# A perceiver layer: cross-attention over a long context, then attention tail

A Trainium2 kernel in raw Bass, and a series of changes to it. Each change is traced through the code, then its result is given.

The kernel runs eight cross-attention phases, one per batch element, each of 26 half steps (two head groups for each of 13 key tiles). PE writes scores, ACT exponentiates them into the four-slot `P32`, DVE or Pool puts the bf16 truncation remainder into `Plo`, and PE accumulates both against `Vs` in `acc2`. Meanwhile the keys and values of the next batch are projected through the two banks `pjb`; `schedule()` and `preparation()` give the step lists that PE, ACT and DVE each walk, while SP and Pool run loops of their own. The tail then uses eight PSUM banks as a ring in the order of the list `uses`: `finish` raises `tail_ps`, a reader waits for its index plus one, and `begin` waits for the reader of the use eight places before. All order between engines comes from semaphores counted by hand.

## The inputs

The reference program's inputs, by name, type and shape:

~~~text
x: float32 [8, 64, 256]
ctx_1024: float32 [8, 1601, 256]
L0_xattn_W_kv: float32 [256, 512]
L0_xattn_W_q: float32 [256, 256]
L0_xattn_W_proj: float32 [256, 256]
L0_xattn_b_proj: float32 [256]
L0_attn_Wq: float32 [256, 256]
L0_attn_bq: float32 [256]
L0_attn_Wk: float32 [256, 256]
L0_attn_bk: float32 [256]
L0_attn_Wv: float32 [256, 256]
L0_attn_bv: float32 [256]
L0_attn_Wo: float32 [256, 256]
L0_attn_bo: float32 [256]
L0_attn_layerscale: float32 [256]
L0_ffn_Wg: float32 [256, 1]
L0_ffn_Wq: float32 [256, 256]
L0_ffn_Wk: float32 [256, 256]
L0_ffn_Wv: float32 [256, 256]
L0_ffn_Wo: float32 [256, 256]
~~~

## The kernel

This version passes the check below. Parts that the changes do not touch are left out, as marked.

~~~python
import math
from contextlib import ExitStack
import concourse.bass as bass
from concourse import mybir
import numpy as np
LAG = 3
AHEAD = 4
K_AT = [0, 1, 2, 3]
AHEAD_AT = [23, 24, 25, 25]
A_AT = [6 + k // 2 for k in range(32)]
V_AT = [(3, 3), (4, 4), (5, 5), (5, 5), (6, 6)] + [(k, k + 1) for k in range(7, 23, 2)]
V_FIRST = 6
Q_AT, M_AT, T_AT = 2, 22, 24
CTX_AT = [6, 6, 12, 18]
LATE_FIRST = True
LO_AT = [0, 1, 2, 3, 4, 5, 9, 13, 17, 21, 23, 24, 25]
def schedule(prepare=True, ahead=True):
    chunks = [(mh, c) for mh in range(2) for c in range(4)]
    steps, split = [], []
    def project(s):
        split.append(("D",) + s)
        return [s]
    def rests():
        out, split[:] = list(split), []
        return out
    for i in range(26):
        late = rests()
        units = [("A", u) for u, at in enumerate(A_AT) if at == i] if prepare else []
        steps += [("S", i)] + ([("R", i - 1)] if i > 0 else [])
        if prepare:
            steps += [("Q",)] if i == Q_AT else []
            steps += [("M",)] if i == M_AT else []
            for k, at in enumerate(K_AT):
                if at == i:
                    steps += project(("K",) + chunks[AHEAD + k] + (False,))
            if LATE_FIRST:
                steps += late
                late = []
            for kt, at in enumerate(V_AT):
                if i in at:
                    steps += [("W", kt)] if at[0] == i else []
                    if at[1] == i:
                        steps += late + project(("V", kt))
                        late = []
            steps += units[:len(units) // 2]
        steps += late
        for k, at in enumerate(AHEAD_AT):
            if ahead and at == i:
                steps += project(("K",) + chunks[k] + (True,))
        if i >= LAG:
            steps.append(("P", i - LAG))
        steps += units[len(units) // 2:]
        if prepare:
            steps += [("T",)] if i == T_AT else []
    steps.append(("R", 25))
    for i in range(26 - LAG, 26):
        steps += [("P", i)] + rests()
    steps.append(("E",))
    return steps
def preparation():
    chunks = [(mh, c) for mh in range(2) for c in range(4)]
    steps, late = [("G", 0), ("G", 1)], []
    for s in [("K",) + c + (False,) for c in chunks] + [("V", v) for v in range(V_FIRST)]:
        steps += ([("W", s[1])] if s[0] == "V" else []) + [s] + late
        late = [("D",) + s]
    steps += late + [("Q",)]
    more = [m for v in range(V_FIRST, 13) for m in (("W", v), ("V", v), ("D", "V", v))]
    more += [m for c in chunks[:AHEAD] for m in (("K",) + c + (True,), ("D", "K") + c + (True,))]
    for u in range(32):
        steps.append(("A", u))
        steps += more[len(more) * u // 32:len(more) * (u + 1) // 32]
    return steps + [("M",), ("T",)]
def perceiver_layer(nc, x, ctxT, w_kv, w_q, w_proj, vecs, w_attn, w_ffn, consts, ms_rows, out):
    f32, f16, bf16 = mybir.dt.float32, mybir.dt.float16, mybir.dt.bfloat16
    ALU, ACT, AX = mybir.AluOpType, mybir.ActivationFunctionType, mybir.AxisListType
    B, NQ, D = 8, 64, 256
    NK = ctxT.shape[3]
    H, DH = 16, 16
    HP = H // 2
    KT = -(-NK // 128)
    HALVES = 2 * KT
    EDGE = [0, 401, 801, 1201, 1601]
    UW = 401
    G_SP = 3
    UNITS = 4 * HP
    PJ_USES = 8 + KT
    NT = 4
    WS = 64.0
    MS = 4096.0
    EXP_SCALE = DH ** -0.5 / (WS * WS)
    EXP_SHIFT = 8.0
    DVE_LO = LO_AT
    POOL_LO = HALVES - len(DVE_LO)
    KD = 12
    EPS = 1e-5
    def knum(kt):
        return min(128, NK - 128 * kt)
    ctx = ExitStack()
    with ctx:
        def sb(name, shape, dt=f32):
            return ctx.enter_context(nc.sbuf_tensor(name, shape, dt))
        def sem(name):
            return ctx.enter_context(nc.semaphore(name))
# ... lines 104 to 119 left out
        CN = sb("consts_sb", [128, consts.shape[1]])
# ... lines 121 to 144 left out
        wf = sb("w_ffn_sb", [128, 2, 4 * D])
        def words(buf, at, shape):
            if len(buf.shape) > 2:
                names = " ".join("abc"[:len(buf.shape) - 1])
                flat = buf[(slice(None),) * len(buf.shape)].rearrange(f"p {names} -> p ({names})")
            else:
                flat = buf[:, :]
            if buf.dtype != f32:
                flat = flat.bitcast(f32)
            v = flat[:, at:at + math.prod(shape)]
            if len(shape) == 2:
                return v.rearrange("p (a b) -> p a b", a=shape[0])
            if len(shape) == 3:
                return v.rearrange("p (a b c) -> p a b c", a=shape[0], b=shape[1])
            if len(shape) == 4:
                return v.rearrange("p (a b c d) -> p a b c d", a=shape[0], b=shape[1], c=shape[2])
            return v
# ... lines 162 to 167 left out
        OT = words(KsF[0], 0, [2, B, NQ])
# ... lines 169 to 171 left out
        x2 = words(KsF[0], 4096, [NT, D])
        x1b = words(KsF[0], 5120, [NT, D])
        qk = words(KsF[1], 0, [NT, 2 * D])
        qkn = words(KsF[1], 2048, [NT, 2 * D])
        kT = words(KsF[1], 4096, [2, NT * 128])
        qT = words(KsF[1], 5120, [2, NT * 128])
        v2 = words(ctx32[0], 0, [NT, D])
        oT = words(ctx32[0], 1024, [2, NT * 128])
        q3T = words(ctx32[0], 2048, [2, NT * 128])
        sg = words(ctx32[1], 0, [NT, NQ])
        aT = words(ctx32[1], 256, [NT, 128])
        o3T = words(ctx32[1], 1280, [2, NT * 128])
        cmp1 = words(ctx32[1], 2304, [NT, NQ])
        cmp2 = words(ctx32[1], 2560, [NT, NQ])
        negm = words(ctx32[1], 2816, [NT, NQ])
        gsm = words(ctx32[1], 3072, [8, NT])
        diag = words(ctx32[1], 768, [NT, NQ])
        kblk = [words(KsF[1], 0, [8, NT * 128]), Qall[:, :, :, :].rearrange("p g h n -> p (g h n)").bitcast(f32)
                .rearrange("p (h n) -> p h n", h=8)]
# ... lines 191 to 197 left out
              .rearrange("p (g n) -> p g n", g=8) for b in range(B)]
        max3x = [sb(f"max3_{t}", [128, H]) for t in range(NT)]
        vlo3 = sb("vlo3", [128, 4, 32])
        o3s = sb("o3s", [128, 4, 32])
        o3r = sb("o3r", [128, 4, 2])
        o3 = words(KsF[1], 4096, [NT, D])
        res = x1
        uses = ["ot0", "ot1"] + [f"x1_{t}" for t in range(NT)] + ["xT0", "xT1"]
        uses += [f"{m}_{t}" for t in range(NT) for m in ("qk", "v")] + ["qT0", "qT1", "kT0", "kT1", "s2", "oT0", "oT1"]
        uses += [f"x2_{t}" for t in range(NT)] + ["yT0", "yT1", "q3_0", "q3_1", "gate", "k3_0", "k3_1", "sel"]
        uses += [f"v3_{b}" for b in range(B)]
        ffn_order = [("s", 0), ("s", 1), ("s", 2), ("s", 3), ("t", 0), ("t", 1), ("p", 0), ("t", 2), ("p", 1),
                     ("t", 3), ("p", 2), ("p", 3)]
        for what, t in ffn_order:
            uses += [f"{dict(s='s3', t='pT', p='pv')[what]}_{t}_{c}" for c in (0, 1)]
        uses += ["zT0", "zT1"] + [f"out_{t}" for t in range(NT)]
        def reader(name):
            stem, _, rest = name.partition("_")
            n = [int(r) for r in rest.split("_")] if rest else []
            at = {"x1": lambda: (x1_ready, n[0] + 1), "xT1": lambda: (xT_dve, 1), "yT1": lambda: (xT_dve, 2),
                  "v": lambda: (v2_ready, n[0] + 1), "qT1": lambda: (qkT_dve, 1), "kT1": lambda: (qkT_dve, 2),
                  "s2": lambda: (sg_ready, 2), "oT1": lambda: (oT_dve, 1), "x2": lambda: (x2_ready, n[0] + 1),
                  "gate": lambda: (diag_ready, 2), "v3": lambda: (v3_ready, 2 * n[0] + 2),
                  "sel": lambda: (negm_ready, 1), "s3": lambda: (s3_max, n[0] + 1),
                  "pT": lambda: (pT_ready, 2 * n[0] + n[1] + 1), "pv": lambda: (o3_ready, 2 * n[0] + n[1] + 1)}
            if stem in at:
                return at[stem]()
            if name == "k3_0":
                return kblk_act, 8
            if name == "k3_1":
                return kblk_dve, 8
            own = [u for u in uses if uses.index(u) % 8 == uses.index(name) % 8 and u in plain]
            return bank_free[uses.index(name) % 8], own.index(name) + 1
        plain = ["ot0", "ot1", "xT0", "yT0", "qT0", "kT0", "oT0", "q3_0", "q3_1", "zT0"] + [f"qk_{t}" for t in range(NT)]
        def done_by(stem, k):
            return reader(f"{stem}{k}")
        def use_bank(name):
            return ring[uses.index(name) % 8]
        bank = [ctx.enter_context(nc.psum_tensor(f"bank{i}", [128, 512], f32)) for i in range(2)]
        acc2 = ctx.enter_context(nc.psum_tensor("acc_banks", [128, 2, 512], f32))
        ab2 = ctx.enter_context(nc.psum_tensor("max_banks", [128, 2, 512], f32))
        pjb = [ctx.enter_context(nc.psum_tensor(f"pj{i}", [128, 512], f32)) for i in range(2)]
# ... lines 240 to 261 left out
        xT_act, xT_dve, qkn_ready, v2_ready = sem("xT_act"), sem("xT_dve"), sem("qkn_ready"), sem("v2_ready")
        qkT_act, qkT_dve, sg_ready, aT_ready = sem("qkT_act"), sem("qkT_dve"), sem("sg_ready"), sem("aT_ready")
        aT_zero, oT_act, oT_dve, x2_ready = sem("aT_zero"), sem("oT_act"), sem("oT_dve"), sem("x2_ready")
        logit_ready, ge_ready, diag_ready = sem("logit_ready"), sem("ge_ready"), sem("diag_ready")
        q3_ready, kblk_act, kblk_dve = sem("q3_ready"), sem("kblk_act"), sem("kblk_dve")
        v3hi_ready, v3_ready, v3_ones = sem("v3hi_ready"), sem("v3_ready"), sem("v3_ones")
        s3_max, s3_sub, p3_ready = sem("s3_max"), sem("s3_sub"), sem("p3_ready")
        pT_ready, pTlo_ready, vlo3_ready, o3_ready = sem("pT_ready"), sem("pTlo_ready"), sem("vlo3_ready"), sem("o3_ready")
        zT_act, zT_dve, res_ready, stored = sem("zT_act"), sem("zT_dve"), sem("res_ready"), sem("stored")
        dve_step, negm_ready = sem("dve_step"), sem("negm_ready")
        steady, first = schedule(), preparation()
        before_last, last_phase = schedule(ahead=False), schedule(prepare=False, ahead=False)
        def walk(engine, step):
            def run(steps, b, n, j):
                for s in steps:
                    ahead = s[-1] is True
                    step(s[:4] if s[0] == "D" else s[:3], b, n + 1 if ahead else n, j, j if ahead else 1 - j)
            run(first, -1, 0, 1)
            with engine.Fori(0, 3) as t:
                for j in range(2):
                    run(steady, 2 * t + j, 2 * t + j + 1, j)
            run(before_last, 6, 7, 0)
            run(last_phase, 7, None, 1)
        pj_order = [q[:3] for q in first if q[0] in ("K", "V") and q[-1] is not True]
        def pj_of(s, n, nb):
            idx = pj_order.index(s)
            return PJ_USES * n + idx, pjb[(PJ_USES * nb + idx) % 2]
        def probs_rest(eng, b, i, j, done):
            kn, g = knum(i // 2), (HALVES * j + i) % 4
            eng.wait_ge(exp_done, HALVES * b + i + 3)
            eng.tensor_tensor(out=Plo[0:kn, g, :], in0=P32[0:kn, g, :],
                              in1=P32[0:kn, g, :].bitcast(bf16)[:, 1::2], op=ALU.subtract).then_inc(done, 1)
        def query_rows(eng, g, done):
            eng.wait_ge(ql_ready, 2 * (g // 4) + 2)
            part = slice(32 * (g % 4), 32 * (g % 4) + 32)
            for row, src in ((0, q_hi), (32, q_hi), (64, q_lo)):
                eng.dma_start(Qall[row:row + 32, g, :, :], src[part, g // 4, :, :]).then_inc(done, 16)
        block = ctx.enter_context(nc.Block())
        @block.sync
        def _(sp):
            sp.dma_start(x_sb[:, :, :], x.rearrange("(t p) d -> p t d", p=128)).then_inc(ld_x, 16)
            sp.dma_start(CN[:, :], consts).then_inc(ld_const, 16)
            sp.dma_start(wkv32[:, :, :], w_kv.rearrange("(c p) n -> p c n", p=128)).then_inc(ld_wkv, 16)
            sp.dma_start(ctx32[0][:, :, :], ctxT[0].rearrange("c p k -> p c k")).then_inc(ctx_ld[0], 16)
            sp.dma_start(ctx32[1][:, :, :], ctxT[1].rearrange("c p k -> p c k")).then_inc(ctx_ld[1], 16)
            def key_operand(b, n, nb, mh):
                sp.wait_ge(pj_free, PJ_USES * n + pj_order.index(("K", mh, 3)) + 3)
                for g in range(4):
                    part = slice(32 * g, 32 * g + 32)
                    for row, src in ((0, Kh), (32, Kl), (64, Kh)):
                        sp.dma_start(Ks[nb][row:row + 32, 4 * mh + g, :],
                                     src[part, mh, :]).then_inc(ks_ready[mh], 16)
            def phase(b, n, nb, load):
                if load:
                    source = sp.snap(b + 2)
                    sp.wait_ge(pj_ready, PJ_USES * (b + 1))
                    sp.dma_start(ctx32[1 - nb][:, :, :],
                                 ctxT[bass.ds(source, 1)].rearrange("o c p k -> p (o c) k")).then_inc(ctx_ld[1 - nb], 16)
                for mh in range(2):
                    key_operand(b, n, nb, mh)
# ... lines 322 to 324 left out
            phase(-1, 0, 0, False)
            sp.wait_ge(q_sp, 48 * G_SP)
            sp.wait_ge(q_pool, 48 * (HP - G_SP))
            sp.dma_start(KsF[1][96:98, :], ms_rows).then_inc(ms_ready, 16)
            sp.dma_start(vec[:, :, :], vecs).then_inc(ld_vec, 16)
            sp.dma_start(w_projs[:, :, :], w_proj.rearrange("h p n -> p h n")).then_inc(ld_tw, 16)
            sp.dma_start(wa[:, :, :], w_attn.rearrange("(c p) n -> p c n", p=128)).then_inc(ld_tw, 16)
            sp.dma_start(wf[:, :, :], w_ffn.rearrange("(c p) n -> p c n", p=128)).then_inc(ld_tw, 16)
            with sp.Fori(0, 3) as t:
                for j in range(2):
# ... lines 335 to 342 left out
        def _(pool):
            for i in range(2):
                pool.memset(Vs[i][:, :, :, 32:33], WS).then_inc(fills, 1)
            pool.memset(epsc[:, :], EPS).then_inc(fills, 1)
            pool.memset(half[:, :], -0.5).then_inc(fills, 1)
            pool.wait_ge(fills, 4)
            pool.wait_ge(ln_step, 3)
            pool.tensor_tensor(out=rstd[:, 0:NT], in0=rstd[:, 0:NT], in1=half[:, 0:NT], op=ALU.pow).then_inc(ln_rstd, 1)
            pool.wait_ge(ctx_ld[0], 16)
            pool.tensor_tensor(out=ctx_lo[0][:, 1, :], in0=ctx32[0][:, 1, :],
                               in1=ctx32[0][:, 1, :].bitcast(bf16)[:, 1::2], op=ALU.subtract).then_inc(clo_ready, 2)
            for g in range(G_SP, HP):
                query_rows(pool, g, q_pool)
            pool.wait_ge(ctx_ld[1], 16)
            for c in range(2):
                pool.tensor_tensor(out=ctx_lo[1][:, c, :], in0=ctx32[1][:, c, :],
                                   in1=ctx32[1][:, c, :].bitcast(bf16)[:, 1::2], op=ALU.subtract).then_inc(clo_ready, 2)
            def phase(b, j, load):
                pieces = [(c, a) for c in range(2) for a in (0, 1)] if load else []
                for i in range(HALVES):
                    for _ in range(CTX_AT.count(i) if pieces else 0):
                        if len(pieces) == 4:
                            pool.wait_ge(ctx_ld[j], 8 * b + 32 if j == 0 else 8 * b + 24)
                        c, a = pieces.pop(0)
                        cols = slice(EDGE[2 * a], EDGE[2 * a + 2])
                        pool.tensor_tensor(out=ctx_lo[j][:, c, cols], in0=ctx32[j][:, c, cols],
                                           in1=ctx32[j][:, c, :].bitcast(bf16)[:, 2 * cols.start + 1:2 * cols.stop:2],
                                           op=ALU.subtract).then_inc(clo_ready, 1)
                    if i not in DVE_LO:
                        probs_rest(pool, b, i, j, lo_pool)
            with pool.Fori(0, 3) as t:
                for j in range(2):
                    phase(2 * t + j, j, True)
            phase(6, 0, False)
            phase(7, 1, False)
            pool.wait_ge(ld_vec, 16)
            pool.wait_ge(xn_ready, NT)
            for t in range(NT):
                pool.tensor_tensor(out=x_sb[:, t, :], in0=x_sb[:, t, :], in1=b_proj, op=ALU.add).then_inc(xb_ready, 1)
            pool.wait_ge(attn_ready, B)
            pool.memset(aT[:, :, :], 0.0).then_inc(aT_zero, 1)
            for b in range(B):
                pool.tensor_copy(v3[b][:, :, 32:34], hm2.unsqueeze(1).to_broadcast([128, 8, 2])).then_inc(v3_ones, 1)
            pool.tensor_tensor(out=vec[:, 4, :], in0=b_o, in1=lscale, op=ALU.mult).then_inc(x1_free, 1)
            for k, w in enumerate((NT, 2 * NT, NT)):
                pool.wait_ge(ve_ready, k + 1)
                pool.tensor_tensor(out=rstd[:, 0:w], in0=rstd[:, 0:w], in1=half[:, 0:w], op=ALU.pow)\
                    .then_inc(rstd_ready, 1)
                if k == 0:
                    pool.wait_ge(x1_free, 1)
                    pool.wait_ge(x1_ready, NT)
                    for t in range(NT):
                        pool.tensor_tensor(out=x1b[:, t, :], in0=x1[:, t, :], in1=vec[:, 4, :], op=ALU.add)\
                            .then_inc(x1b_ready, 1)
            for t in range(NT):
                pool.wait_ge(s3_max, t + 1)
                pool.tensor_tensor(out=s3[t], in0=s3[t], in1=max3x[t][:, :].unsqueeze(2).to_broadcast([128, H, NQ]),
                                   op=ALU.subtract).then_inc(s3_sub, 1)
        @block.scalar
        def _(act):
            act.dma_start(wq32[:, :, :], w_q.rearrange("(c p) n -> p c n", p=128)).then_inc(ld_wq, 16)
            act.sem_inc(exp_done, 2)
            act.wait_ge(ld_const, 16)
            act.activation(ident16[:, :], ident, ACT.Copy).then_inc(id16_ready, 1)
# ... lines 407 to 411 left out
            def step(s, b, n, j, nb):
                if s[0] == "S":
                    i = s[1]
                    kn, g = knum(i // 2), (HALVES * j + i) % 4
                    act.wait_ge(st_ready, HALVES * b + i + 1)
                    act.wait_ge(pv_done, HALVES * b + i + 1)
                    act.activation(P32[0:kn, g, :], bank[i % 2][0:kn, :], ACT.Exp, bias=EXP_SHIFT,
                                   scale=EXP_SCALE).then_inc(exp_done, 1)
                elif s[0] == "G":
                    mh = s[1]
                    act.wait_ge(q_ps, mh + 1)
                    for h2 in range(2):
                        act.activation(q_hi[:, mh, h2, :], ring[mh], ACT.Copy, scale=qmask[:, h2:h2 + 1])\
                            .then_inc(qh_ready, 1)
                elif s[0] == "K":
                    mh, c = s[1:]
                    p, pj = pj_of(s, n, nb)
                    if (mh, c) == (0, 0) and not (isinstance(n, int) and n == 0):
                        for half_of_heads in range(2):
                            act.wait_ge(ks_ready[half_of_heads], 16 * KD * n)
                    act.wait_ge(pj_ready, p + 1)
                    act.activation(Kh[:, mh, EDGE[c]:EDGE[c + 1]], pj[:, 0:EDGE[c + 1] - EDGE[c]], ACT.Copy)\
                        .then_inc(hi_done, 1)
                elif s[0] == "V":
                    kt = s[1]
                    p, pj = pj_of(s, n, nb)
                    kn = knum(kt)
                    if kt == 0 and not (isinstance(n, int) and n == 0):
                        act.wait_ge(pv_done, HALVES * b + 4)
                    act.wait_ge(pj_ready, p + 1)
                    act.activation(Vs[nb][0:kn, kt, :, 0:32],
                                   pj[0:kn, 0:D].rearrange("p (g n) -> p g n", g=HP), ACT.Copy)\
                        .then_inc(hi_done, 1)
                elif s[0] == "Q":
                    if not (isinstance(n, int) and n == 0):
                        act.wait_ge(st_ready, HALVES * b + 1)
                    else:
                        act.wait_ge(q_sp, 48 * G_SP)
                        act.wait_ge(q_pool, 48 * (HP - G_SP))
                    act.activation(Qcur[nb][0:96, :, :, :], Qall[0:96, :, :, bass.ds(n * NQ, NQ)], ACT.Copy)\
                        .then_inc(qcur_ready, 1)
                elif s[0] == "T":
                    act.wait_ge(mt_ready, n + 1)
                    act.activation(Qcur[nb][96:98, :, :, :].rearrange("p g h q -> p (g h q)"),
                                   ab2[96:98, :, :].rearrange("p a n -> p (a n)"), ACT.Copy)\
                        .then_inc(m_rows, 1)
                elif s[0] == "E":
                    act.wait_ge(pv_done, HALVES * (b + 1) + 4)
                    act.activation(vlo_part[:, :, :].rearrange("p (a g) n -> p a g n", a=2),
                                   acc2[:, :, 0:260].rearrange("p a (g n) -> p a g n", g=4)[:, :, :, 33:65],
                                   ACT.Copy).then_inc(vlo_copied, 1)
            walk(act, step)
            def taken(name):
                act.wait_ge(tail_ps, uses.index(name) + 1)
            def gone(ins, name):
                return ins.then_inc(bank_free[uses.index(name) % 8], 1)
            for k in range(2):
                taken(f"ot{k}")
# ... lines 470 to 477 left out
            for b2 in range(2):
                rows = slice(64 * b2, 64 * b2 + 64)
                last = act.activation(sg[rows, :, :],
                                      use_bank("s2")[rows, :].rearrange("p (t s) -> p t s", t=NT)[:, :, rows],
                                      ACT.Exp, scale=-1.0 / 16.0, bias=math.log(NQ)).then_inc(sg_ready, 1)
            taken("oT0")
            gone(act.activation(oT[:, 0, :], use_bank("oT0"), ACT.Copy), "oT0")
# ... lines 485 to 502 left out
            for what, t in ffn_order:
                if what == "s":
                    act.wait_ge(s3_sub, t + 1)
                    act.activation(s3[t], s3[t], ACT.Exp, scale=DH ** -0.5).then_inc(p3_ready, 1)
                elif what == "t":
                    for c in range(2):
# ... lines 509 to 523 left out
        def _(dve):
# ... lines 525 to 542 left out
                                  ALU.subtract, ALU.mult).then_inc(xn_ready, 1)
            dve.wait_ge(wh_ready, 1)
            dve.scalar_tensor_tensor(out=Wkv_lo[:, :, :], in0=wkv32[:, :, :], scalar=WS, in1=Wkv[:, :, :],
                                     op0=ALU.mult, op1=ALU.subtract).then_inc(wl_ready, 1)
            dve.wait_ge(ctx_ld[0], 16)
            dve.tensor_tensor(out=ctx_lo[0][:, 0, :], in0=ctx32[0][:, 0, :],
                              in1=ctx32[0][:, 0, :].bitcast(bf16)[:, 1::2], op=ALU.subtract).then_inc(clo_ready, 2)
            def step(s, b, n, j, nb):
                if s[0] == "R":
                    if s[1] in DVE_LO:
                        probs_rest(dve, b, s[1], j, lo_dve)
                elif s[0] == "G":
                    mh = s[1]
                    dve.wait_ge(qh_ready, 2 * mh + 2)
                    for h2 in range(2):
                        dve.scalar_tensor_tensor(out=q_lo[:, mh, h2, :], in0=ring[mh], scalar=qmask[:, h2:h2 + 1],
                                                 in1=q_hi[:, mh, h2, :], op0=ALU.mult, op1=ALU.subtract)\
                            .then_inc(ql_ready, 1)
                elif s[0] == "D":
                    s = s[1:]
                    p, pj = pj_of(s, n, nb)
                    dve.wait_ge(hi_done, p + 1)
                    if s[0] == "K":
                        mh, c = s[1:]
                        cols = slice(EDGE[c], EDGE[c + 1])
                        dve.tensor_tensor(out=Kl[:, mh, cols], in0=pj[:, 0:EDGE[c + 1] - EDGE[c]],
                                          in1=Kh[:, mh, cols], op=ALU.subtract).then_inc(pj_free, 1)
                    else:
                        kt, kn = s[1], knum(s[1])
                        V = Vs[nb]
                        dve.tensor_tensor(out=V[0:kn, kt, :, 33:65],
                                          in0=pj[0:kn, 0:D].rearrange("p (g n) -> p g n", g=HP),
                                          in1=V[0:kn, kt, :, 0:32], op=ALU.subtract).then_inc(pj_free, 1)
                elif s[0] == "A":
                    u = s[1]
                    dve.wait_ge(a_ready, UNITS * n + u + 1)
                    dve.tensor_reduce(m2[:, u // 4, u % 4:u % 4 + 1], ab2[:, u % 2, 0:UW], AX.X, ALU.max)\
                        .then_inc(a_free, 1)
                elif s[0] == "M":
                    dve.wait_ge(a_free, UNITS * (n + 1) + 2)
                    dve.tensor_reduce(mneg[:, :], m2[:, :, :], AX.X, ALU.max, negate=True).then_inc(mm_step, 1)
                    dve.wait_ge(mm_step, 2 * n + 1)
                    dve.tensor_scalar(mm[:, :, 0], mneg[:, :], 1.0 / MS, None, ALU.mult).then_inc(mm_step, 1)
                    dve.wait_ge(mm_step, 2 * n + 2)
                    dve.scalar_tensor_tensor(out=mm[:, :, 1], in0=mneg[:, :], scalar=1.0 / MS, in1=mm[:, :, 0],
                                             op0=ALU.mult, op1=ALU.subtract).then_inc(mm_ready, 1)
                elif s[0] == "E":
                    dve.wait_ge(vlo_copied, b + 1)
                    av = acc2[:, :, 0:260].rearrange("p a (g n) -> p a g n", g=4)
                    for h2 in range(2):
                        rows, cols = slice(64 * h2, 64 * h2 + 64), slice(16 * h2, 16 * h2 + 16)
                        dve.tensor_tensor(out=osum[rows, :, :].rearrange("p (a g) n -> p a g n", a=2),
                                          in0=av[rows, :, :, cols],
                                          in1=vlo_part[rows, :, cols].rearrange("p (a g) n -> p a g n", a=2),
                                          op=ALU.add).then_inc(epi_step, 1)
                    dve.reciprocal(rsum[:, :].rearrange("p (a g) -> p a g", a=2), av[:, :, :, 32])\
                        .then_inc(acc_free, 1)
                    dve.wait_ge(acc_free, b + 2)
                    dve.wait_ge(epi_step, 2 * b + 2)
                    dve.tensor_tensor(out=attn_out[:, bass.ds(b, 1), :].rearrange("p o (g n) -> p (o g) n", g=HP),
                                      in0=osum[:, :, :],
                                      in1=rsum[:, :].unsqueeze(2).to_broadcast([128, HP, DH]),
                                      op=ALU.mult).then_inc(attn_ready, 1)
            walk(dve, step)
            chain = [0]
            def link(ins):
                chain[0] += 1
                ins.then_inc(dve_step, 1)
                dve.wait_ge(dve_step, chain[0])
            def taken(name):
                dve.wait_ge(tail_ps, uses.index(name) + 1)
            def gone(ins, name):
                return ins.then_inc(bank_free[uses.index(name) % 8], 1)
            norms = [0]
            def norm(src, w, dst, done, order):
# ... lines 618 to 638 left out
            taken("xT1")
            dve.tensor_copy(xT[:, 1, :], use_bank("xT1")).then_inc(xT_dve, 1)
            def qk_block(k):
                return qk[:, k // 2, D * (k % 2):D * (k % 2) + D]
            def qk_stats(t):
                dve.wait_ge(*reader(f"qk_{t}"))
                for k in (2 * t, 2 * t + 1):
                    ins = dve.bn_stats(stats[:, k, :], qk_block(k))
                return ins
# ... lines 648 to 693 left out
            def rows_of(v):
                return v.unsqueeze(2).to_broadcast([128, NT, NQ])
            def cols_of(m):
                return m.unsqueeze(1).to_broadcast([128, NT, NQ])
            dve.tensor_tensor(out=diag, in0=cols_of(id64), in1=rows_of(gsm[:, 2, :]), op=ALU.mult)\
                .then_inc(diag_ready, 1)
            taken("gate")
            G = use_bank("gate")[:, 0:NT * NQ].rearrange("p (t n) -> p t n", t=NT)
# ... lines 702 to 710 left out
            dve.tensor_tensor(out=diag, in0=cols_of(id64), in1=rows_of(gsm[:, 5, :]), op=ALU.mult)\
                .then_inc(diag_ready, 1)
            taken("k3_1")
            for h in range(8):
# ... lines 715 to 717 left out
            dve.tensor_scalar(negm, use_bank("sel")[:, 0:NT * NQ].rearrange("p (t n) -> p t n", t=NT),
                                   1e30, -1e30, ALU.mult, ALU.add).then_inc(negm_ready, 1)
            dve.wait_ge(negm_ready, 1)
            for b in range(B):
                src = use_bank(f"v3_{b}")[:, 0:D].rearrange("p (g n) -> p g n", g=8)
                dve.wait_ge(v3hi_ready, 2 * b + 2)
                for h2 in range(2):
                    cols = slice(16 * h2, 16 * h2 + 16)
                    dve.scalar_tensor_tensor(out=v3[b][:, :, 34 + 16 * h2:50 + 16 * h2], in0=src[:, :, cols],
                                             scalar=hm2[:, h2:h2 + 1], in1=v3[b][:, :, cols],
                                             op0=ALU.mult, op1=ALU.subtract).then_inc(v3_ready, 1)
            for what, t in ffn_order:
                if what == "s":
                    for c in range(2):
                        taken(f"s3_{t}_{c}")
                        link(dve.tensor_tensor(out=s3[t][:, 8 * c:8 * c + 8, :],
                                               in0=use_bank(f"s3_{t}_{c}").rearrange("p (h n) -> p h n", h=8),
                                               in1=negm[:, t, :].unsqueeze(1).to_broadcast([128, 8, NQ]), op=ALU.add))
                    dve.tensor_reduce(max3x[t][:, :], s3[t], AX.X, ALU.max).then_inc(s3_max, 1)
                elif what == "t":
                    for c in range(2):
# ... lines 739 to 760 left out
        def _(pe):
# ... lines 762 to 771 left out
            def hi(nb, c, a, w):
                return ctx32[nb][:, c, :].bitcast(bf16)[:, 2 * a + 1:2 * (a + w):2]
            def step(s, b, n, j, nb):
                if s[0] == "S":
                    i = s[1]
                    kt, kn = i // 2, knum(i // 2)
                    if i == 0:
                        pe.wait_ge(m_rows, b + 1)
                        pe.wait_ge(ms_ready, 32)
                    pe.wait_ge(exp_done, HALVES * b + i + 1)
                    for q in range(4):
                        g = 4 * (i % 2) + q
                        last = pe.matmul(bank[i % 2][0:kn, 128 * q:128 * q + 128],
                                         Ks[j][0:98, g, 128 * kt:128 * kt + kn],
                                         Qcur[j][0:98, g, :, :].rearrange("p h q -> p (h q)"),
                                         start=True, stop=True)
                    last.then_inc(st_ready, 1)
                elif s[0] == "P":
                    i = s[1]
                    kt, kn, r = i // 2, knum(i // 2), (HALVES * j + i) % 4
                    if i == 0:
                        pe.wait_ge(pj_free, PJ_USES * (b + 1) + 2)
                        pe.wait_ge(acc_free, b + 1)
                    if i in DVE_LO:
                        pe.wait_ge(lo_dve, len(DVE_LO) * b + DVE_LO.index(i) + 1)
                    else:
                        pool_lo = [q for q in range(HALVES) if q not in DVE_LO]
                        pe.wait_ge(lo_pool, len(pool_lo) * b + pool_lo.index(i) + 1)
                    for q in range(4):
                        g = 4 * (i % 2) + q
                        o = acc2[:, i % 2, 65 * q:65 * q + 65]
                        pe.matmul(o, P32[0:kn, r, 128 * q:128 * q + 128].bitcast(bf16)[:, 1::2],
                                  Vs[j][0:kn, kt, g, :], start=(kt == 0 and q == 0), stop=False,
                                  skip_group_check=True)
                        last = pe.matmul(o[:, 0:33], Plo[0:kn, r, 128 * q:128 * q + 128],
                                         Vs[j][0:kn, kt, g, 0:33], start=False, stop=(kt == KT - 1),
                                         skip_group_check=True)
# ... lines 809 to 843 left out
                elif s[0] == "A":
# ... lines 845 to 851 left out
                    pe.matmul(ab2[:, u % 2, 0:UW], Qcur[nb][0:96, g, :, :].rearrange("p h q -> p (h q)"),
                              Ks[nb][0:96, g, a:a + UW], start=True, stop=True).then_inc(a_ready, 1)
                elif s[0] == "T":
                    pe.wait_ge(mm_ready, n + 1)
# ... lines 856 to 862 left out
            walk(pe, step)
            def begin(name):
                k = uses.index(name)
                if k >= 8:
                    wait_for, count = reader(uses[k - 8])
                    pe.wait_ge(wait_for, count)
                return use_bank(name)
            def finish(ins):
                ins.then_inc(tail_ps, 1)
            def transposed(name, src, w=NT, written=None, count=0):
                o = begin(name)
                for t in range(w):
                    if written:
                        pe.wait_ge(written, count + t + 1)
                    last = pe.transpose(o[:, 128 * t:128 * t + 128], src(t), ident)
                finish(last)
            def product(o, pairs):
                for k, (l, r) in enumerate(pairs):
                    last = pe.matmul(o, l, r, start=(k == 0), stop=(k == len(pairs) - 1))
                return last
            tile = [slice(128 * t, 128 * t + 128) for t in range(NT)]
            pe.wait_ge(attn_ready, B)
            for k in range(2):
                transposed(f"ot{k}", lambda b: attn_out[:, 4 * k + b, :], 4)
            for k in range(2):
                pe.wait_ge(*done_by("ot", k))
            pe.wait_ge(ld_tw, 48)
            for t in range(NT):
                finish(product(begin(f"x1_{t}")[:, 0:D],
                               [(OT[:, h2, 2 * t:2 * t + 2, :].rearrange("p b q -> p (b q)"), w_projs[:, h2, :])
                                for h2 in range(2)]))
            for c in range(2):
                transposed(f"xT{c}", lambda t: xln[:, t, 128 * c:128 * c + 128], NT, xln_ready)
            pe.wait_ge(*done_by("xT", 0))
            pe.wait_ge(xT_dve, 1)
            for t in range(NT):
                finish(product(begin(f"qk_{t}"), [(xT[:, c, tile[t]], wa[:, c, 0:2 * D]) for c in range(2)]))
                finish(product(begin(f"v_{t}")[:, 0:D], [(xT[:, c, tile[t]], wa[:, c, 2 * D:3 * D]) for c in range(2)]))
            for k, m in enumerate("qk"):
                for c in range(2):
                    a = D * k + 128 * c
                    transposed(f"{m}T{c}", lambda t: qkn[:, t, a:a + 128], NT, qkn_ready, NT * k)
            for m in "qk":
                pe.wait_ge(*done_by(m + "T", 0))
            pe.wait_ge(qkT_dve, 2)
            o = begin("s2")
            for t in range(NT):
                last = product(o[:, tile[t]], [(kT[:, c, tile[t]], qT[:, c, tile[t]]) for c in range(2)])
            finish(last)
            pe.wait_ge(aT_ready, 2)
            pe.wait_ge(v2_ready, NT)
            for c in range(2):
                o = begin(f"oT{c}")
                for t in range(NT):
                    last = pe.matmul(o[:, tile[t]], v2[:, t, 128 * c:128 * c + 128], aT[:, t, :], start=True, stop=True)
                finish(last)
            pe.wait_ge(*done_by("oT", 0))
            pe.wait_ge(oT_dve, 1)
            for t in range(NT):
                finish(product(begin(f"x2_{t}")[:, 0:D], [(oT[:, c, tile[t]], wa[:, c, 3 * D:4 * D]) for c in range(2)]))
            for c in range(2):
                transposed(f"yT{c}", lambda t: xln[:, t, 128 * c:128 * c + 128], NT, xln_ready, NT)
            pe.wait_ge(*done_by("yT", 0))
            pe.wait_ge(xT_dve, 2)
            for k, m in enumerate("qk"):
                for c in range(2):
                    finish(product(begin(f"{m}3_{c}"), [(wf[:, i, D * k + 128 * c:D * k + 128 * c + 128], xT[:, i, :])
                                                        for i in range(2)]))
                pe.wait_ge(diag_ready, k + 1)
                finish(pe.matmul(begin(("gate", "sel")[k])[:, 0:NT * NQ], blk, diag.rearrange("p t n -> p (t n)"),
                                 start=True, stop=True))
            for b in range(B):
                o = begin(f"v3_{b}")
                for h2 in range(2):
                    last = product(o[64 * h2:64 * h2 + 64, 0:D],
                                   [(xT[:, c, NQ * b:NQ * b + NQ], wf[:, c, 2 * D:3 * D]) for c in range(2)])
                finish(last)
            for c in range(2):
                pe.wait_ge(*done_by("q3_", c))
            pe.wait_ge(kblk_act, 8)
            pe.wait_ge(kblk_dve, 8)
            for what, t in ffn_order:
                if what == "s":
                    for c in range(2):
                        o = begin(f"s3_{t}_{c}")
                        for b2 in range(2):
                            a = NQ * (2 * t + b2)
                            last = pe.matmul(o[64 * b2:64 * b2 + 64, :].rearrange("p (h n) -> p h n", h=8),
                                             q3T[:, c, a:a + NQ], kblk[c][:, :, a:a + NQ], start=True, stop=True)
                        finish(last)
                elif what == "t":
                    pe.wait_ge(p3_ready, t + 1)
                    for c in range(2):
                        transposed(f"pT_{t}_{c}", lambda g: s3[t][:, 8 * c + 2 * g:8 * c + 2 * g + 2, :]
                                   .rearrange("p h n -> p (h n)"), 4)
                else:
                    if t == 0:
                        pe.wait_ge(v3_ones, B)
                        pe.wait_ge(v3_ready, 2 * B)
                    for c in range(2):
                        pe.wait_ge(pTlo_ready, 2 * t + c + 1)
                        o = begin(f"pv_{t}_{c}")
                        for b2 in range(2):
                            rows = slice(64 * b2, 64 * b2 + 64)
                            for q in range(4):
                                g = 4 * c + q
                                v = v3[2 * t + b2][:, g, :]
                                pe.matmul(o[rows, 66 * q:66 * q + 66], pT[t][:, g, rows].bitcast(bf16)[:, 1::2], v,
# ... lines 971 to 981 left out
def host_constants():
    import numpy as np
    p = np.arange(128)[:, None]
    c = np.arange(128)[None, :]
    parts = [p == c, p // 64 == c // 64, p % 64 == c[:, :64], c[:, :64] < p % 64, p // 16 == c[:, :8],
             64.0 * (p // 64 == c[:, :2]), 64.0 * ((p % 32) // 16 == c[:, :2])]
    return np.concatenate([np.asarray(m, np.float32) for m in parts], axis=1)
def kernel(**inputs):
# ... lines 990 to 993 left out
    B, NQ, D = a["x"].shape
    NK = a["ctx_1024"].shape[1]
# ... lines 996 to 1012 left out
    args = [nc.dram_tensor(k, v.shape, mybir.dt.from_np(v.dtype), kind="ExternalInput").ap() for k, v in arrays.items()]
    out = nc.dram_tensor("out", (B * NQ, D), mybir.dt.float32, kind="ExternalOutput").ap()
# ... lines 1015 to 1018 left out
~~~

## The check

Each version is built for the chip and then run in the instruction-level simulator with its race detector on. The run must end, and the outputs must be finite and agree with the reference within bounds. A version can fail by a data race (a PSUM bank conflict among them), a semaphore race, a deadlock, NaN or inf, wrong values, a read of memory that it has not written, or a refusal by the build. The simulator fills memory that was never written with NaN and refuses most reads of bytes that still belong to an earlier tile.

## Change 1, to the kernel above

~~~diff
--- before.py
+++ after.py
@@ -178,6 +178,7 @@
         v2 = words(ctx32[0], 0, [NT, D])
         oT = words(ctx32[0], 1024, [2, NT * 128])
         q3T = words(ctx32[0], 2048, [2, NT * 128])
+        xT2 = words(ctx32[0], 0, [2 * B, 2, NQ]).rearrange("p (c b) r n -> p c b r n", c=2)
         sg = words(ctx32[1], 0, [NT, NQ])
         aT = words(ctx32[1], 256, [NT, 128])
         o3T = words(ctx32[1], 1280, [2, NT * 128])
@@ -206,7 +207,7 @@
         uses += [f"{m}_{t}" for t in range(NT) for m in ("qk", "v")] + ["qT0", "qT1", "kT0", "kT1", "s2", "oT0", "oT1"]
         uses += [f"x2_{t}" for t in range(NT)] + ["yT0", "yT1", "q3_0", "q3_1", "gate", "k3_0", "k3_1", "sel"]
         uses += [f"v3_{b}" for b in range(B)]
-        ffn_order = [("s", 0), ("s", 1), ("s", 2), ("s", 3), ("t", 0), ("t", 1), ("p", 0), ("t", 2), ("p", 1),
+        ffn_order = [("s", 0), ("s", 1), ("s", 2), ("t", 0), ("s", 3), ("t", 1), ("p", 0), ("t", 2), ("p", 1),
                      ("t", 3), ("p", 2), ("p", 3)]
         for what, t in ffn_order:
             uses += [f"{dict(s='s3', t='pT', p='pv')[what]}_{t}_{c}" for c in (0, 1)]
@@ -268,6 +269,7 @@
         s3_max, s3_sub, p3_ready = sem("s3_max"), sem("s3_sub"), sem("p3_ready")
         pT_ready, pTlo_ready, vlo3_ready, o3_ready = sem("pT_ready"), sem("pTlo_ready"), sem("vlo3_ready"), sem("o3_ready")
         zT_act, zT_dve, res_ready, stored = sem("zT_act"), sem("zT_dve"), sem("res_ready"), sem("stored")
+        twice_ready = sem("twice_ready")
         dve_step, negm_ready = sem("dve_step"), sem("negm_ready")
         steady, first = schedule(), preparation()
         before_last, last_phase = schedule(ahead=False), schedule(prepare=False, ahead=False)
@@ -394,6 +396,12 @@
                     for t in range(NT):
                         pool.tensor_tensor(out=x1b[:, t, :], in0=x1[:, t, :], in1=vec[:, 4, :], op=ALU.add)\
                             .then_inc(x1b_ready, 1)
+            pool.wait_ge(*reader("yT0"))
+            pool.wait_ge(xT_dve, 2)
+            for c in range(2):
+                for twin in range(2):
+                    pool.tensor_copy(xT2[:, c, :, twin, :], xT[:, c, :].rearrange("p (b n) -> p b n", b=B))\
+                        .then_inc(twice_ready, 1)
             for t in range(NT):
                 pool.wait_ge(s3_max, t + 1)
                 pool.tensor_tensor(out=s3[t], in0=s3[t], in1=max3x[t][:, :].unsqueeze(2).to_broadcast([128, H, NQ]),
@@ -933,10 +941,9 @@
                                  start=True, stop=True))
             for b in range(B):
                 o = begin(f"v3_{b}")
-                for h2 in range(2):
-                    last = product(o[64 * h2:64 * h2 + 64, 0:D],
-                                   [(xT[:, c, NQ * b:NQ * b + NQ], wf[:, c, 2 * D:3 * D]) for c in range(2)])
-                finish(last)
+                pe.wait_ge(twice_ready, 4)
+                finish(product(o[:, 0:D], [(xT2[:, c, b, :, :].rearrange("p r n -> p (r n)"), wf[:, c, 2 * D:3 * D])
+                                           for c in range(2)]))
             for c in range(2):
                 pe.wait_ge(*done_by("q3_", c))
             pe.wait_ge(kblk_act, 8)
~~~

The change has Pool copy each batch's `xT` columns twice into a new `xT2`, so that each `v3` product is one 128-row accumulation, and moves `("t", 0)` ahead of `("s", 3)`. Two things are to be checked: whether Pool's writes to `xT2` follow the last reads of `v2` and `oT`, and whether every engine and bank wait still fits the new `ffn_order`.

`xT2` takes 16 × 2 × 64 = 2048 words from word 0 of `ctx32[0]`: exactly `v2` (0 to 1023) and `oT` (1024 to 2047), with `q3T` starting at 2048. PE reads `v2` for the `oT` products and `oT` for the `x2` products, both ahead of `yT0` in its program. Pool first waits for `*reader("yT0")`, which is `bank_free[3]` at 1, the count PE also takes before it reads `xT`. The Trainium skill, "TensorE: Matmul & The Clock Gate", says that matmuls finish in program order, so both buffers have been read. `xT_dve` 2 covers the other half of `xT`, and four copies give PE its `twice_ready` 4.

`uses` is built from `ffn_order`, and PE, ACT and DVE loop over that same list. `s3_3_0` now has index 51 and waits for index 43, `s3_0_0`: `s3_max` 1. `pT_0_0` and `pT_0_1`, at 49 and 50, wait for `v3_ready` 14 and 16, raised before DVE's loop. PE's `("t", 0)` needs `p3_ready` 1, from score step 0, and Pool's subtractions keep the order 0 to 3. Every wait points to an earlier entry.

Verdict: it passes the check.

Result: the version passed the check.

## Change 2, on top of change 1

~~~diff
--- before.py
+++ after.py
@@ -8,12 +8,12 @@
 K_AT = [0, 1, 2, 3]
 AHEAD_AT = [23, 24, 25, 25]
 A_AT = [6 + k // 2 for k in range(32)]
-V_AT = [(3, 3), (4, 4), (5, 5), (5, 5), (6, 6)] + [(k, k + 1) for k in range(7, 23, 2)]
+V_AT = [(2, 2), (3, 3), (4, 4), (5, 5), (6, 6), (6, 7)] + [(k, k + 1) for k in range(8, 22, 2)]
 V_FIRST = 6
 Q_AT, M_AT, T_AT = 2, 22, 24
 CTX_AT = [6, 6, 12, 18]
 LATE_FIRST = True
-LO_AT = [0, 1, 2, 3, 4, 5, 9, 13, 17, 21, 23, 24, 25]
+LO_AT = [0, 1, 3, 4, 5, 11, 17, 23, 24, 25]
 def schedule(prepare=True, ahead=True):
     chunks = [(mh, c) for mh in range(2) for c in range(4)]
     steps, split = [], []
@@ -207,7 +207,7 @@
         uses += [f"{m}_{t}" for t in range(NT) for m in ("qk", "v")] + ["qT0", "qT1", "kT0", "kT1", "s2", "oT0", "oT1"]
         uses += [f"x2_{t}" for t in range(NT)] + ["yT0", "yT1", "q3_0", "q3_1", "gate", "k3_0", "k3_1", "sel"]
         uses += [f"v3_{b}" for b in range(B)]
-        ffn_order = [("s", 0), ("s", 1), ("s", 2), ("t", 0), ("s", 3), ("t", 1), ("p", 0), ("t", 2), ("p", 1),
+        ffn_order = [("s", 0), ("s", 1), ("s", 2), ("s", 3), ("t", 0), ("t", 1), ("p", 0), ("t", 2), ("p", 1),
                      ("t", 3), ("p", 2), ("p", 3)]
         for what, t in ffn_order:
             uses += [f"{dict(s='s3', t='pT', p='pv')[what]}_{t}_{c}" for c in (0, 1)]
~~~

The change moves several value projections to other steps through `V_AT`, gives DVE fewer remainders through `LO_AT`, and restores the earlier `ffn_order`. Two things are to be checked: whether `schedule()` issues projections in the order of `pj_order`, on which the counts of `pj_ready`, `hi_done` and `key_operand`'s `pj_free` rest, and whether the `lo_dve` and `lo_pool` waits match the new split.

`K_AT` puts `("K", 1, 3)` at step 3, and the first `V_AT` entry now puts `("V", 0)` at step 2. PE issues K(1,2), V0, K(1,3), V1, whose indices in `pj_order` are 6, 8, 7, 9. `pj_of` picks the bank by parity, so K(1,3) and V1 share one; with `nb` 1, 21 + 7 and 21 + 9 are both even: `pj0`.

`pj_free` counts `D` steps without names. DVE's step 3 holds D of K(1,2) and V0, seventh and eighth of this context; step 4 holds R3 and then D of K(1,3), the ninth. A two-bank rotation frees index 9 at eight. V1's product therefore goes ahead after D of V0 and writes `pj0`, which DVE's subtraction for K(1,3) has still to read. The Trainium skill, "PSUM — Partial Sum Buffer", says the hardware does not arbitrate such a pair.

`key_operand` for `mh` 1 passes at the same eight, before `Kl` is complete: a second race from the same order. The remainder split is consistent: 10 for DVE, 16 for Pool.

Verdict: it fails with a data race.

Result: the version failed with a data race.

~~~text
PsumBankConflict: PSUM bank conflict (core 0): PE WRITE(pj0) and the earlier DVE READ(pj0) both use PSUM bank 6, partitions 0-31, and nothing orders them: the earlier instruction is DVE instruction #87 and engine PE is only synchronized with DVE instructions through #85. Two engines may not access one 2048-byte PSUM bank within the same 32-partition quadrant at the same time, reads included and whether or not their bytes overlap (here partitions 0-127 on DVE and 0-127 on PE): the bank is one single-ported RAM per partition and the hardware does not arbitrate. On trn2 the NEFF runs to completion and NRT reports TRAINIUM_NC_ERROR_TYPE_PSUM_COLLISION (NRT_EXEC_COMPLETED_WITH_ERR, code 1004), a colliding read can return corrupted data and a colliding Activation or DVE write is mostly dropped; measured for every pairing of a PE write, an Activation read or write and a DVE read or write in one block, clean across quadrants and across banks. Order the two with a semaphore wait, or put them on different banks. (neuron-cc's scheduler fences such pairs, in a pass concourse does not run; Tile serializes the accesses to each PSUM bank.)
[cut]
~~~

## Change 3, on top of change 1

~~~diff
--- before.py
+++ after.py
@@ -9,11 +9,12 @@
 AHEAD_AT = [23, 24, 25, 25]
 A_AT = [6 + k // 2 for k in range(32)]
 V_AT = [(3, 3), (4, 4), (5, 5), (5, 5), (6, 6)] + [(k, k + 1) for k in range(7, 23, 2)]
-V_FIRST = 6
+V_FIRST = 9
 Q_AT, M_AT, T_AT = 2, 22, 24
 CTX_AT = [6, 6, 12, 18]
 LATE_FIRST = True
-LO_AT = [0, 1, 2, 3, 4, 5, 9, 13, 17, 21, 23, 24, 25]
+LAST_LO_AT = [i for i in range(26) if i % 5 not in (1, 3) or i > 22]
+LO_AT = [0, 1, 3, 4, 5, 11, 17, 23, 24, 25]
 def schedule(prepare=True, ahead=True):
     chunks = [(mh, c) for mh in range(2) for c in range(4)]
     steps, split = [], []
@@ -89,7 +90,7 @@
     MS = 4096.0
     EXP_SCALE = DH ** -0.5 / (WS * WS)
     EXP_SHIFT = 8.0
-    DVE_LO = LO_AT
+    DVE_LO, LAST_LO = LO_AT, LAST_LO_AT
     POOL_LO = HALVES - len(DVE_LO)
     KD = 12
     EPS = 1e-5
@@ -207,7 +208,7 @@
         uses += [f"{m}_{t}" for t in range(NT) for m in ("qk", "v")] + ["qT0", "qT1", "kT0", "kT1", "s2", "oT0", "oT1"]
         uses += [f"x2_{t}" for t in range(NT)] + ["yT0", "yT1", "q3_0", "q3_1", "gate", "k3_0", "k3_1", "sel"]
         uses += [f"v3_{b}" for b in range(B)]
-        ffn_order = [("s", 0), ("s", 1), ("s", 2), ("t", 0), ("s", 3), ("t", 1), ("p", 0), ("t", 2), ("p", 1),
+        ffn_order = [("s", 0), ("s", 1), ("s", 2), ("s", 3), ("t", 0), ("t", 1), ("p", 0), ("t", 2), ("p", 1),
                      ("t", 3), ("p", 2), ("p", 3)]
         for what, t in ffn_order:
             uses += [f"{dict(s='s3', t='pT', p='pv')[what]}_{t}_{c}" for c in (0, 1)]
@@ -288,6 +289,8 @@
         def pj_of(s, n, nb):
             idx = pj_order.index(s)
             return PJ_USES * n + idx, pjb[(PJ_USES * nb + idx) % 2]
+        def rests_of(b):
+            return LAST_LO if isinstance(b, int) and b == B - 1 else DVE_LO
         def probs_rest(eng, b, i, j, done):
             kn, g = knum(i // 2), (HALVES * j + i) % 4
             eng.wait_ge(exp_done, HALVES * b + i + 3)
@@ -370,7 +373,7 @@
                         pool.tensor_tensor(out=ctx_lo[j][:, c, cols], in0=ctx32[j][:, c, cols],
                                            in1=ctx32[j][:, c, :].bitcast(bf16)[:, 2 * cols.start + 1:2 * cols.stop:2],
                                            op=ALU.subtract).then_inc(clo_ready, 1)
-                    if i not in DVE_LO:
+                    if i not in rests_of(b):
                         probs_rest(pool, b, i, j, lo_pool)
             with pool.Fori(0, 3) as t:
                 for j in range(2):
@@ -557,7 +560,7 @@
                               in1=ctx32[0][:, 0, :].bitcast(bf16)[:, 1::2], op=ALU.subtract).then_inc(clo_ready, 2)
             def step(s, b, n, j, nb):
                 if s[0] == "R":
-                    if s[1] in DVE_LO:
+                    if s[1] in rests_of(b):
                         probs_rest(dve, b, s[1], j, lo_dve)
                 elif s[0] == "G":
                     mh = s[1]
@@ -800,11 +803,12 @@
                     if i == 0:
                         pe.wait_ge(pj_free, PJ_USES * (b + 1) + 2)
                         pe.wait_ge(acc_free, b + 1)
-                    if i in DVE_LO:
-                        pe.wait_ge(lo_dve, len(DVE_LO) * b + DVE_LO.index(i) + 1)
+                    by_dve = rests_of(b)
+                    by_pool = [q for q in range(HALVES) if q not in by_dve]
+                    if i in by_dve:
+                        pe.wait_ge(lo_dve, len(DVE_LO) * b + by_dve.index(i) + 1)
                     else:
-                        pool_lo = [q for q in range(HALVES) if q not in DVE_LO]
-                        pe.wait_ge(lo_pool, len(pool_lo) * b + pool_lo.index(i) + 1)
+                        pe.wait_ge(lo_pool, (HALVES - len(DVE_LO)) * b + by_pool.index(i) + 1)
                     for q in range(4):
                         g = 4 * (i % 2) + q
                         o = acc2[:, i % 2, 65 * q:65 * q + 65]
~~~

The change raises `V_FIRST`, shortens `LO_AT`, gives the last phase its own split through `LAST_LO_AT` and `rests_of`, and restores the earlier `ffn_order`. Two things are to be checked: whether Pool, DVE and PE take the same split in every phase, with `lo_dve` and `lo_pool` counts to match, and whether `preparation()` still issues projections in an order its semaphore counts allow.

`rests_of(b)` returns `LAST_LO` only for the integer 7. Inside `Fori`, `b` is an expression of `t`, and phase 6 is another integer, so phases 0 to 6 use `DVE_LO`. Phase 7 is `phase(7, 1, False)` on Pool and `run(last_phase, 7, None, 1)` on DVE and PE, and all three call `rests_of(b)`. `LO_AT` has 10 entries, so seven phases leave `lo_dve` at 70 and `lo_pool` at 7 × 16 = 112. `LAST_LO_AT` has 17: PE waits for 71 to 87 and for 113 to 121, and DVE and Pool raise 17 and 9 in rising order of `i`.

`preparation()` lists eight K chunks and V0 to V8, then takes V9 to V12 from `more`, so `pj_order` gives V tile `kt` index 8 + `kt` for any `V_FIRST`. In that first list each `D` follows the next projection, and the last is flushed before `Q`; in `more` each `D` stands right behind its own projection; counts rise in index order. `more` has 4 × 3 + 4 × 2 = 20 entries, sliced over 32 `A` steps without a gap, and every `A` stays behind `Q`. The restored `ffn_order` feeds `uses` and the three engine loops alike.

Verdict: it passes the check.

Result: the version passed the check.

## Change 4, on top of change 3

~~~diff
--- before.py
+++ after.py
@@ -903,17 +903,19 @@
                 finish(product(begin(f"x1_{t}")[:, 0:D],
                                [(OT[:, h2, 2 * t:2 * t + 2, :].rearrange("p b q -> p (b q)"), w_projs[:, h2, :])
                                 for h2 in range(2)]))
+            pe.wait_ge(xln_ready, NT)
             for c in range(2):
-                transposed(f"xT{c}", lambda t: xln[:, t, 128 * c:128 * c + 128], NT, xln_ready)
+                transposed(f"xT{c}", lambda t: xln[:, t, 128 * c:128 * c + 128])
             pe.wait_ge(*done_by("xT", 0))
             pe.wait_ge(xT_dve, 1)
             for t in range(NT):
                 finish(product(begin(f"qk_{t}"), [(xT[:, c, tile[t]], wa[:, c, 0:2 * D]) for c in range(2)]))
                 finish(product(begin(f"v_{t}")[:, 0:D], [(xT[:, c, tile[t]], wa[:, c, 2 * D:3 * D]) for c in range(2)]))
+            pe.wait_ge(qkn_ready, 2 * NT)
             for k, m in enumerate("qk"):
                 for c in range(2):
                     a = D * k + 128 * c
-                    transposed(f"{m}T{c}", lambda t: qkn[:, t, a:a + 128], NT, qkn_ready, NT * k)
+                    transposed(f"{m}T{c}", lambda t: qkn[:, t, a:a + 128])
             for m in "qk":
                 pe.wait_ge(*done_by(m + "T", 0))
             pe.wait_ge(qkT_dve, 2)
@@ -932,8 +934,9 @@
             pe.wait_ge(oT_dve, 1)
             for t in range(NT):
                 finish(product(begin(f"x2_{t}")[:, 0:D], [(oT[:, c, tile[t]], wa[:, c, 3 * D:4 * D]) for c in range(2)]))
+            pe.wait_ge(xln_ready, 2 * NT)
             for c in range(2):
-                transposed(f"yT{c}", lambda t: xln[:, t, 128 * c:128 * c + 128], NT, xln_ready, NT)
+                transposed(f"yT{c}", lambda t: xln[:, t, 128 * c:128 * c + 128])
             pe.wait_ge(*done_by("yT", 0))
             pe.wait_ge(xT_dve, 2)
             for k, m in enumerate("qk"):
~~~

The change replaces PE's per-tile waits on `xln_ready` and `qkn_ready` inside `transposed` by one wait for the full count before each group of transposes. Two things are to be checked: whether all `2 * NT` increments of `qkn_ready` can arrive before PE issues `qT0`, and whether `xln_ready` reaches `NT` and `2 * NT` without work that needs `xT` or `yT` transposes first.

In the version it starts from, `qT0` and `qT1` need `qkn_ready` 1 to 4 and the `kT` uses 5 to 8; now all eight precede `qT0`. PE issues the four `qk_` and four `v_` products ahead of that wait, and `qk_stats(t)` needs only `reader(f"qk_{t}")`. Pool gives each normalisation one `pow`, of widths `NT`, `2 * NT`, `NT`. The second covers all eight q and k blocks at once, so the statistics of every block precede the first normalised one. `norm(src, w, dst, done, order)` takes one width and one `done`, and no use name. The later four blocks are made from `qk` and that `rstd`, as the first four are, and no transpose is an input. The count reaches 8 while PE is parked.

For `xT0` the old loop already waited up to `NT` before its fourth transpose, and for `yT0` up to `2 * NT`. Only the fourth goes to `finish`; the first three raise nothing, so holding them back withholds no event from any engine. The `x1` and `x2` products that feed `xln` are issued earlier, and each read now follows a count at least as high as before.

Verdict: it passes the check.

Result: the version passed the check.

## Change 5, on top of change 3

~~~diff
--- before.py
+++ after.py
@@ -9,11 +9,11 @@
 AHEAD_AT = [23, 24, 25, 25]
 A_AT = [6 + k // 2 for k in range(32)]
 V_AT = [(3, 3), (4, 4), (5, 5), (5, 5), (6, 6)] + [(k, k + 1) for k in range(7, 23, 2)]
-V_FIRST = 9
+V_FIRST = 6
 Q_AT, M_AT, T_AT = 2, 22, 24
 CTX_AT = [6, 6, 12, 18]
 LATE_FIRST = True
-LAST_LO_AT = [i for i in range(26) if i % 5 not in (1, 3) or i > 22]
+LAST_LO_AT = [i for i in range(26) if i % 3 != 1 or i > 22]
 LO_AT = [0, 1, 3, 4, 5, 11, 17, 23, 24, 25]
 def schedule(prepare=True, ahead=True):
     chunks = [(mh, c) for mh in range(2) for c in range(4)]
@@ -903,17 +903,19 @@
                 finish(product(begin(f"x1_{t}")[:, 0:D],
                                [(OT[:, h2, 2 * t:2 * t + 2, :].rearrange("p b q -> p (b q)"), w_projs[:, h2, :])
                                 for h2 in range(2)]))
+            pe.wait_ge(xln_ready, NT)
             for c in range(2):
-                transposed(f"xT{c}", lambda t: xln[:, t, 128 * c:128 * c + 128], NT, xln_ready)
+                transposed(f"xT{c}", lambda t: xln[:, t, 128 * c:128 * c + 128])
             pe.wait_ge(*done_by("xT", 0))
             pe.wait_ge(xT_dve, 1)
             for t in range(NT):
                 finish(product(begin(f"qk_{t}"), [(xT[:, c, tile[t]], wa[:, c, 0:2 * D]) for c in range(2)]))
                 finish(product(begin(f"v_{t}")[:, 0:D], [(xT[:, c, tile[t]], wa[:, c, 2 * D:3 * D]) for c in range(2)]))
+            pe.wait_ge(qkn_ready, 2 * NT)
             for k, m in enumerate("qk"):
                 for c in range(2):
                     a = D * k + 128 * c
-                    transposed(f"{m}T{c}", lambda t: qkn[:, t, a:a + 128], NT, qkn_ready, NT * k)
+                    transposed(f"{m}T{c}", lambda t: qkn[:, t, a:a + 128])
             for m in "qk":
                 pe.wait_ge(*done_by(m + "T", 0))
             pe.wait_ge(qkT_dve, 2)
@@ -932,8 +934,9 @@
             pe.wait_ge(oT_dve, 1)
             for t in range(NT):
                 finish(product(begin(f"x2_{t}")[:, 0:D], [(oT[:, c, tile[t]], wa[:, c, 3 * D:4 * D]) for c in range(2)]))
+            pe.wait_ge(xln_ready, 2 * NT)
             for c in range(2):
-                transposed(f"yT{c}", lambda t: xln[:, t, 128 * c:128 * c + 128], NT, xln_ready, NT)
+                transposed(f"yT{c}", lambda t: xln[:, t, 128 * c:128 * c + 128])
             pe.wait_ge(*done_by("yT", 0))
             pe.wait_ge(xT_dve, 2)
             for k, m in enumerate("qk"):
~~~

The change sets `V_FIRST` back to 6, gives DVE another share of the last phase through `LAST_LO_AT`, and hoists PE's `xln_ready` and `qkn_ready` waits before their transposes. Two things are to be checked: whether all `2 * NT` increments of `qkn_ready` can arrive before PE issues `qT0`, and whether last-phase waits on `lo_dve` and `lo_pool` count the new split correctly.

`qk_stats(t)` waits for `reader(f"qk_{t}")`, and PE has all four `qk_` products issued before its new `pe.wait_ge(qkn_ready, 2 * NT)`. Pool's second `pow` spans `2 * NT` columns after `ve_ready` 2, so one instruction serves the q blocks and the k blocks. `norm` receives one `w` and one `done`, and no use name that could stand for a `qT` or `kT` bank. Eight increments therefore arrive with PE stopped. The `xln_ready` waits of `NT` and `2 * NT` were already demanded before the fourth transpose of `xT0` and `yT0`, the only one that `finish` signals from, so nothing is withheld.

`LAST_LO_AT` keeps 15 of the steps 0 to 22, where `i % 3` is not 1, and adds 23, 24 and 25: 18 for DVE, 8 for Pool. Seven phases of 10 and 16 leave `lo_dve` at 70 and `lo_pool` at 112. In phase 7 PE waits for 71 to 88 and 113 to 120, by position in the lists that DVE and Pool also take from `rests_of`. With `V_FIRST` 6, V5 ends the first list and `more` begins at V6, so V tile `kt` has index 8 + `kt`.

Verdict: it passes the check.

Result: the version passed the check.

## Change 6, to the kernel above

~~~diff
--- before.py
+++ after.py
@@ -891,17 +891,19 @@
                 finish(product(begin(f"x1_{t}")[:, 0:D],
                                [(OT[:, h2, 2 * t:2 * t + 2, :].rearrange("p b q -> p (b q)"), w_projs[:, h2, :])
                                 for h2 in range(2)]))
+            pe.wait_ge(xln_ready, NT)
             for c in range(2):
-                transposed(f"xT{c}", lambda t: xln[:, t, 128 * c:128 * c + 128], NT, xln_ready)
+                transposed(f"xT{c}", lambda t: xln[:, t, 128 * c:128 * c + 128])
             pe.wait_ge(*done_by("xT", 0))
             pe.wait_ge(xT_dve, 1)
             for t in range(NT):
                 finish(product(begin(f"qk_{t}"), [(xT[:, c, tile[t]], wa[:, c, 0:2 * D]) for c in range(2)]))
                 finish(product(begin(f"v_{t}")[:, 0:D], [(xT[:, c, tile[t]], wa[:, c, 2 * D:3 * D]) for c in range(2)]))
+            pe.wait_ge(qkn_ready, 2 * NT)
             for k, m in enumerate("qk"):
                 for c in range(2):
                     a = D * k + 128 * c
-                    transposed(f"{m}T{c}", lambda t: qkn[:, t, a:a + 128], NT, qkn_ready, NT * k)
+                    transposed(f"{m}T{c}", lambda t: qkn[:, t, a:a + 128])
             for m in "qk":
                 pe.wait_ge(*done_by(m + "T", 0))
             pe.wait_ge(qkT_dve, 2)
~~~

The change replaces PE's per-tile waits before the `xT`, `qT` and `kT` transposes by single waits on `xln_ready` and `qkn_ready`, leaving the `yT` transposes as they were. Two things are to be checked: whether `qkn_ready` can reach `2 * NT` before PE issues `qT0`, and whether `xln_ready` can reach `NT` before PE issues `xT0`.

`transposed` used to wait for `qkn_ready` 1 to 4 in `qT0` and `qT1` and 5 to 8 in the `kT` uses, so the new wait asks four more increments before `qT0`. Their inputs come earlier: PE has issued every `qk_` and `v_` product, and `qk_stats(t)` waits only for `reader(f"qk_{t}")`. Pool's loop over `(NT, 2 * NT, NT)` makes one `pow` per pass, and the second holds `rstd` for all eight blocks, q and k together. `norm(src, w, dst, done, order)` gets one width and one semaphore and names no PSUM use; a k block needs `qk` and `rstd`, not a transposed q. The count gets to `2 * NT` with PE waiting.

For `xT0` the fourth transpose already stood behind `xln_ready` 4, and `finish(last)` hangs on that fourth one alone. The first three raise no semaphore, so delaying them hides nothing that another engine waits for. The four `x1_` products, from which `xln` comes, precede the wait. `yT0` and `yT1` keep their own counts, `NT` + 1 to `2 * NT`, above the `NT` already taken.

Verdict: it passes the check.

Result: the version passed the check.
